# A change to a kernel

A Trainium2 kernel in raw Bass. Each change is traced through the code before it is run; then its result is given, and at the end why.

## The inputs

From the reference program:

~~~python
kernel_name = 'mk_hybrid_d1_jaxref_r8_e1bbb4'
~~~

The reference program's inputs, by name, type and shape:

~~~text
L0_attn_a_x: float32 [4, 512, 128]
L0_attn_a_Wq: float32 [128, 128]
L0_attn_a_bq: float32 [128]
L0_attn_a_Wk: float32 [128, 128]
L0_attn_a_bk: float32 [128]
L0_attn_a_Wv: float32 [128, 128]
L0_attn_a_bv: float32 [128]
L0_attn_a_Wo: float32 [128, 128]
L0_attn_a_bo: float32 [128]
L0_attn_b_Wqkv_w: float32 [3072, 128]
L0_attn_b_Wqkv_b: float32 [3072]
L0_attn_b_Wo_w: float32 [128, 1024]
L0_attn_b_Wo_b: float32 [128]
L0_attn_b_ghost: float32 [16]
L0_ffn_W_r: float32 [128, 128]
L0_ffn_W_k: float32 [128, 128]
L0_ffn_W_v: float32 [128, 128]
L0_ffn_mu_r: float32 [128]
L0_ffn_mu_k: float32 [128]
~~~

## The kernel

This version passes the check below. Parts that the changes do not touch are left out, as marked.

~~~python
from contextlib import ExitStack
import concourse.bass as bass
from concourse import mybir
F32 = mybir.dt.float32
F32R = mybir.dt.float32r
BF16 = mybir.dt.bfloat16
ALU = mybir.AluOpType
ACT = mybir.ActivationFunctionType
AX_X = mybir.AxisListType.X
P = 128
B = 4
S = 512
TILES = S // P
EPS = 1e-5
HEADS = 16
HD_A = P // HEADS
GROUP = 4
GROUPS = HEADS // GROUP
BLK = GROUP * HD_A
SCALE_A = HD_A ** -0.5
M_ROWS = 3 * BLK
HD_B = 64
PAIRS = HEADS // 2
SCALE_B = HD_B ** -0.5
CAUSAL = TILES * (TILES + 1) // 2 * P
ROW_AT = [P * i * (i + 1) // 2 for i in range(TILES + 1)]
COL_AT = [sum((TILES - k) * P for k in range(n)) for n in range(TILES + 1)]
UNITS = [(0,), (1,), (2, 3)]
def nth(b, per, n):
# ... lines 30 to 40 stand in the diff
    batch(B - 1, True, True, False)
    batch(B, True, False, False)
class Chip:
    def __init__(self, nc, ctx):
        self.nc, self.ctx = nc, ctx
    def sb(self, name, shape, dt=F32):
        return self.ctx.enter_context(self.nc.sbuf_tensor(name, shape, dt))
    def sems(self, *names):
        return [self.ctx.enter_context(self.nc.semaphore(n)) for n in names]
def memory(c):
    c.ps = c.ctx.enter_context(c.nc.psum_tensor("ps", [P, 8, 512], F32))
    c.x_res = c.sb("x_res", [P, B * TILES, P])
# ... lines 53 to 78 left out
    c.wr = c.sb("wr", [P, P])
    c.wk = c.sb("wk", [P, P])
    c.wv = c.sb("wv", [P, P])
    c.mu = c.sb("mu", [P, 2])
# ... lines 83 to 87 left out
    c.xn_hi = c.sb("xn_hi", [P, S], F32R)
    c.xn_lo = c.sb("xn_lo", [P, S], F32R)
    c.v_a = c.sb("v_a", [P, TILES, HEADS, BLK])
    c.q_stack = c.sb("q_stack", [P, GROUPS, S], F32R)
    c.k_group = c.sb("k_group", [P, S], F32R)
    c.stack = c.sb("stack", [P, 8, S], F32R)
    c.neg_max = c.sb("neg_max", [P, GROUP, TILES])
    c.max_cols = c.sb("max_cols", [P, TILES, BLK // 2, 2])
    c.probs = c.sb("probs", [P, 8, TILES * S])
    c.o_sb = c.sb("o_sb", [P, S])
# ... lines 98 to 103 stand in the diff
    c.sum_b = c.sb("sum_b", [P, HEADS, TILES])
    c.den_b = c.sb("den_b", [P, 2, TILES])
    c.inv_b = c.sb("inv_b", [P, 2, TILES])
    c.inv_wide = c.sb("inv_wide", [P, TILES, 2, HD_B])
    c.inv_chan = c.sb("inv_chan", [P, S])
def semaphores(c):
    c.first_loaded, c.ka_loaded, c.qa_loaded, c.va_loaded, c.x_loaded, c.boa_loaded, c.woa_loaded = c.sems(
        "first_loaded", "ka_loaded", "qa_loaded", "va_loaded", "x_loaded", "boa_loaded", "woa_loaded")
    c.wb_loaded, c.later_loaded, c.out_stored = c.sems("wb_loaded", "later_loaded", "out_stored")
    c.w_hi, c.w_lo, c.set_const, c.wb_scaled, c.wb_high, c.wb_low = c.sems(
        "w_hi", "w_lo", "set_const", "wb_scaled", "wb_high", "wb_low")
    c.ln_stats, c.ln_mean, c.ln_eps, c.ln_rstd, c.ln_xn, c.ln_turned = c.sems(
        "ln_stats", "ln_mean", "ln_eps", "ln_rstd", "ln_xn", "ln_turned")
    c.xn_hi_ok, c.xn_lo_ok, c.x_bias = c.sems(
        "xn_hi_ok", "xn_lo_ok", "x_bias")
    c.va_ps, c.va_ok, c.ka_ps, c.ka_hi, c.ka_lo, c.km_dve, c.km_act = c.sems(
        "va_ps", "va_ok", "ka_ps", "ka_hi", "ka_lo", "km_dve", "km_act")
    c.qa_ps, c.qa_hi, c.qa_lo, c.n_ps, c.n_max, c.m_hi = c.sems(
        "qa_ps", "qa_hi", "qa_lo", "n_ps", "n_max", "m_hi")
    c.m_lo, c.m_turned, c.m_set, c.t_ps, c.t_exp, c.oa_ps = c.sems(
        "m_lo", "m_turned", "m_set", "t_ps", "t_exp", "oa_ps")
    c.oa_sb, c.oa_turned, c.oa_inv, c.oa_tok, c.at_turned, c.at_sb = c.sems(
        "oa_sb", "oa_turned", "oa_inv", "oa_tok", "at_turned", "at_sb")
    c.woa_ps, c.a_added = c.sems(
        "woa_ps", "a_added")
    c.vb_ps, c.vb_ok, c.qb_ps, c.qb_hi, c.qb_lo, c.kb_ps = c.sems(
        "vb_ps", "vb_ok", "qb_ps", "qb_hi", "qb_lo", "kb_ps")
    c.kb_hi, c.kb_lo, c.s_ps, c.s_max, c.s_exp, c.xp_ps = c.sems(
        "kb_hi", "kb_lo", "s_ps", "s_max", "s_exp", "xp_ps")
    c.xp_act, c.xp_dve, c.den_ok, c.inv_ok, c.wide_ok, c.inv_turned = c.sems(
# ... lines 134 to 140 stand in the diff
        "r_tanh", "k_relu", "kact_ok", "v_ps", "gated_ok", "f_added")
def setup(c, d):
    raw = c.probs[:].rearrange("p s n -> p (s n)")
# ... lines 144 to 147 left out
    with c.nc.Block() as block:
        @block.sync
        def _(sp):
            sp.dma_start(c.x_res[:, 0:TILES, :], d["x"][0].rearrange("(t p) d -> p t d", p=P))\
              .then_inc(c.first_loaded, 16)
            sp.dma_start(raw_ka, d["wka"]).then_inc(c.ka_loaded, 16)
            sp.dma_start(raw_qa, d["wqa"]).then_inc(c.qa_loaded, 16)
            sp.dma_start(raw_va, d["wva"]).then_inc(c.va_loaded, 16)
            for b in range(1, B):
                sp.dma_start(c.x_res[:, b * TILES:(b + 1) * TILES, :],
                             d["x"][b].rearrange("(t p) d -> p t d", p=P)).then_inc(c.x_loaded, 16)
        @block.scalar
        def _(act):
            for dst, src in ((c.ident[:], d["ident"]), (c.bka[:], d["bka"]), (c.head_mask[:], d["head_mask"]),
                             (c.bqa[:], d["bqa"]), (c.bva[:], d["bva"].partition_broadcast(P))):
                act.dma_start(dst, src).then_inc(c.first_loaded, 16)
            act.dma_start(c.boa[:], d["boa"].partition_broadcast(P)).then_inc(c.boa_loaded, 16)
            act.dma_start(c.woa[:], d["woa"]).then_inc(c.woa_loaded, 16)
            act.wait_ge(c.first_loaded, 6 * 16)
        @block.vector
        def _(dve):
            n = 0
            for hi, lo, w, loaded in ((c.wka_hi[:], c.wka_lo[:], raw_ka, c.ka_loaded),
                                      (c.wqa_hi[:], c.wqa_lo[:], raw_qa, c.qa_loaded),
                                      (c.wva_hi[:], c.wva_lo[:], raw_va, c.va_loaded)):
                dve.wait_ge(loaded, 16)
                dve.tensor_copy(hi, w).then_inc(c.w_hi, 1)
                n += 1
                dve.wait_ge(c.w_hi, n)
                dve.tensor_tensor(lo, w, hi.bitcast(F32), ALU.subtract).then_inc(c.w_lo, 1)
        @block.gpsimd
        def _(pool):
# ... lines 180 to 188 stand in the diff
    for dst, src in ((c.v_b[:].rearrange("p t n -> p (t n)")[:, 0:3 * HEADS * HD_B], d["wb"]),
                     (c.causal[:], d["causal"]), (c.bqkb[:], d["bqkb"])):
        sp.dma_start(dst, src).then_inc(c.wb_loaded, 16)
    for dst, src in ((c.wr[:], d["wr"]), (c.wk[:], d["wk"]), (c.wv[:], d["wv"]), (c.mu[:], d["mu"]),
# ... lines 193 to 195 left out
        sp.dma_start(dst, src).then_inc(c.later_loaded, 16)
        n += 16
    sp.wait_ge(c.later_loaded, n)
def split_later_weights(c, pool):
    raw = c.v_b[:].rearrange("p t n -> p (t n)")
    n_q = HEADS * HD_B
    pool.wait_ge(c.wb_loaded, 3 * 16)
    pool.tensor_scalar(raw[:, 0:n_q], raw[:, 0:n_q], SCALE_B, None, ALU.mult).then_inc(c.wb_scaled, 1)
    pool.tensor_scalar(c.bqkb[:, 0, :], c.bqkb[:, 0, :], SCALE_B, None, ALU.mult).then_inc(c.wb_scaled, 1)
# ... lines 205 to 207 left out
    for n in range(3):
# ... lines 209 to 211 left out
        pool.tensor_tensor(c.wb_lo[:, w], raw[:, w], c.wb_hi[:, w].bitcast(F32), ALU.subtract)\
            .then_inc(c.wb_low, 1)
def ln_statistics(c, dve, l, b):
    k = l * B + b
    for t in range(TILES):
        dve.bn_stats(c.stats[:, t, :], c.x_res[:, bass.ds(b * TILES + t, 1), :]
                     .rearrange("p a d -> p (a d)")).then_inc(c.ln_stats, 1)
    dve.wait_ge(c.ln_eps, k)
    dve.wait_ge(c.ln_stats, nth(k, TILES, TILES))
    dve.memset(c.ln_carry[:], 0.0)
    for t in range(TILES):
        dve.bn_aggr(c.mean_var[:, t, :], c.stats[:, t, :]).then_inc(c.ln_mean, 1)
def ln_normalise(c, dve, l, b):
    k = l * B + b
    dve.wait_ge(c.ln_rstd, k + 1)
    dve.wait_ge(c.ln_turned, k)
    for t in range(TILES):
        dve.tensor_scalar(c.xn[:, t, :], c.x_res[:, bass.ds(b * TILES + t, 1), :]
                          .rearrange("p a d -> p (a d)"), c.mean_var[:, t, 0:1], c.rstd[:, t:t + 1],
                          ALU.subtract, ALU.mult).then_inc(c.ln_xn, 1)
def ln_pool(c, pool, l, b):
    k = l * B + b
    pool.wait_ge(c.ln_mean, nth(k, TILES, TILES))
    pool.tensor_tensor(c.var_eps[:], c.mean_var[:, :, 1], c.eps[:], ALU.add).then_inc(c.ln_eps, 1)
    pool.wait_ge(c.ln_eps, k + 1)
    pool.wait_ge(c.ln_xn, nth(k, TILES, 0))
    pool.tensor_tensor(c.rstd[:], c.var_eps[:], c.minus_half[:], ALU.pow).then_inc(c.ln_rstd, 1)
def ln_tensor(c, pe, l, b, bank):
    k = l * B + b
    for t in range(TILES):
        pe.wait_ge(c.ln_xn, nth(k, TILES, t + 1))
        mm = pe.transpose(c.ps[:, bank, t * P:(t + 1) * P], c.xn[:, t, :], c.ident[:])
    mm.then_inc(c.ln_turned, 1)
# ... lines 245 to 249 left out
def add_bias(c, pool, l, b, bias):
    pool.wait_ge(c.ln_xn, nth(l * B + b, TILES, TILES))
# ... lines 252 to 257 stand in the diff
    HALVES = HEADS * 2
    def k_stack(g, j):
        return c.stack[:, GROUP * (g % 2) + j, :]
    def q_stack(g):
# ... lines 262 to 268 stand in the diff
            def project_k(b, g):
                three_passes(pe, ps[:, 7, :], (c.wka_hi[:, g % GROUPS, :], c.wka_lo[:, g % GROUPS, :]), (c.xn_hi[:], c.xn_lo[:]))\
# ... lines 271 to 275 left out
            def project_values(b):
                pe.wait_ge(c.qa_lo, nth(b, GROUPS, 3))
                for t in range(TILES):
                    tok = slice(t * P, (t + 1) * P)
                    mm = three_passes(pe, ps[:, 7, tok], (c.xn_hi[:, tok], c.xn_lo[:, tok]),
                                      (c.wva_hi[:], c.wva_lo[:]))
                mm.then_inc(c.va_ps, 1)
# ... lines 283 to 294 left out
            def turn_maxima(b, g):
                pe.wait_ge(c.m_lo, nth(b, GROUPS, g + 1))
                for qt in range(TILES):
                    mm = pe.transpose(ps[0:BLK, 7, qt * P:(qt + 1) * P],
                                      c.max_cols[:, qt, :, :].rearrange("p a b -> p (a b)"), c.ident[:])
                mm.then_inc(c.m_turned, 1)
            def scores_turned(b, g, i):
# ... lines 302 to 307 left out
                mm = pe.matmul(ps[:, 2 + 2 * (half % 2) + kt % 2, :], k_stack(g, j)[:, kt * P:(kt + 1) * P],
                               q_stack(g), start=True, stop=True)
                if kt % 2 == 1:
                    mm.then_inc(c.t_ps, 1)
            def times_values(b, g, kt):
# ... lines 313 to 316 left out
                for j in range(GROUP):
                    mm = pe.matmul(ps[BLK * j:BLK * (j + 1), 6, :], c.v_a[:, kt, (GROUP * g + j) % HEADS, :],
                                   probs(g, j)[:, kt * S:(kt + 1) * S], start=(kt == 0), stop=(kt == TILES - 1))
                if kt == TILES - 1:
                    mm.then_inc(c.oa_ps, 1)
            def turn_output(b, g):
                pe.wait_ge(c.oa_sb, nth(b, GROUPS, g + 1))
                for qt in range(TILES):
                    mm = pe.transpose(ps[:, 7, qt * P:(qt + 1) * P], c.o_sb[:, qt * P:(qt + 1) * P], c.ident[:])
                mm.then_inc(c.oa_turned, 1)
            def turn_batch(b):
                pe.wait_ge(c.oa_tok, nth(b, GROUPS, 0))
                for t in range(TILES):
                    mm = pe.transpose(ps[:, 7, t * P:(t + 1) * P], c.a_tok[:, t, :], c.ident[:])
                mm.then_inc(c.at_turned, 1)
            def output_product(b):
                pe.wait_ge(c.at_sb, nth(b, 1, 0))
                for t in range(TILES):
                    mm = pe.matmul(ps[:, 7, t * P:(t + 1) * P], c.a_chan[:, t * P:(t + 1) * P], c.woa[:],
                                   start=True, stop=True)
                mm.then_inc(c.woa_ps, 1)
            def step(b, s, prev, own, more):
# ... lines 339 to 345 left out
                for i in range(16):
# ... lines 347 to 350 left out
                    if i == maxima_at:
# ... lines 352 to 355 left out
                        else:
                            pe.wait_ge(c.qa_lo, nth(b, GROUPS, s + 1))
                            if s == 3:
                                pe.wait_ge(c.a_added, nth(b, 1, 0))
# ... lines 360 to 363 left out
                    if own and more and s == 3 and i == 4:
                        pe.wait_ge(c.m_set, nth(b, GROUPS, s))
                        ln_tensor(c, pe, 0, b + 1, 7)
                    if i == output_at:
                        if own and more and s == 3:
# ... lines 369 to 379 left out
                        project_q(b, s + 1)
                    if (own if s >= 2 else prev) and i in VALUES_AT:
# ... lines 382 to 387 stand in the diff
                        turn_batch(b)
                if prev and not own and s == 2:
                    output_product(b)
            ln_tensor(c, pe, 0, 0, 7)
            pe.wait_ge(c.xn_lo_ok, 1)
            project_k(-1, 4)
# ... lines 394 to 402 stand in the diff
                rows = slice(BLK, 2 * BLK)
                dve.wait_ge(c.ka_hi, nth(b, GROUPS, g + 1))
                dve.scalar_tensor_tensor(out=c.k_group[rows, :], in0=ps[rows, 7, :], scalar=c.bka[rows, g % GROUPS:g % GROUPS + 1],
                                         in1=c.k_group[rows, :].bitcast(F32), op0=ALU.add, op1=ALU.subtract)\
                   .then_inc(c.ka_lo, 1)
            def q_low(b, g):
                rows = slice(2 * BLK, 3 * BLK)
                dve.wait_ge(c.qa_hi, nth(b, GROUPS, g + 1))
                dve.scalar_tensor_tensor(out=q_stack(g)[rows, :], in0=ps[rows, 7, :],
                                         scalar=c.bqa[rows, g % GROUPS:g % GROUPS + 1], in1=q_stack(g)[rows, :].bitcast(F32),
                                         op0=ALU.add, op1=ALU.subtract).then_inc(c.qa_lo, 1)
            def mask_keys(b, g):
                dve.wait_ge(c.ka_lo, nth(b, GROUPS, g + 1))
                dve.wait_ge(c.t_ps, nth(b, HALVES, 8 * (g - 2) + 2))
                dve.tensor_scalar(k_stack(g, 0), c.k_group[:].bitcast(F32), c.head_mask[:, 0:1], None,
                                  ALU.mult).then_inc(c.km_dve, 1)
# ... lines 419 to 426 left out
            def split_maxima(b, g):
# ... lines 428 to 432 left out
                dve.tensor_tensor(c.max_cols[:, :, 0:GROUP, 1], nm, c.max_cols[:, :, 0:GROUP, 0],
                                  ALU.subtract).then_inc(c.m_lo, 1)
            def divide(b, g):
                at = BLK * (g % GROUPS)
                o = ps[:, 7, :].rearrange("p (t j d) -> p t j d", t=TILES, j=GROUP)
                dve.wait_ge(c.oa_turned, nth(b, GROUPS, g + 1))
                dve.reciprocal(c.inv_a[:], o[:, :, :, HD_A]).then_inc(c.oa_inv, 1)
                dve.wait_ge(c.oa_inv, nth(b, GROUPS, g + 1))
                if g == 0:
                    dve.wait_ge(c.at_turned, nth(b, 1, 0))
                dve.tensor_tensor(c.a_tok[:, :, at:at + BLK].rearrange("p t (j d) -> p t j d", j=GROUP),
                                  o[:, :, :, 0:HD_A],
                                  c.inv_a[:].rearrange("p t (j a) -> p t j a", a=1)
                                  .broadcast_to([P, TILES, GROUP, HD_A]), ALU.mult).then_inc(c.oa_tok, 1)
            def keep_values(b):
                dve.wait_ge(c.va_ps, nth(b, 1, 1))
                dve.wait_ge(c.oa_ps, nth(b, GROUPS, 0))
                dve.tensor_tensor(c.v_a[:, :, :, 0:HD_A],
                                  ps[:, 7, :].rearrange("p (t h d) -> p t h d", t=TILES, h=HEADS),
                                  c.bva[:].rearrange("p (a h d) -> p a h d", a=1, h=HEADS)
                                  .broadcast_to([P, TILES, HEADS, HD_A]), ALU.add).then_inc(c.va_ok, 1)
            def add_output(b):
                dve.wait_ge(c.woa_ps, nth(b, 1, 0))
                dve.wait_ge(c.x_bias, nth(b, 1, 0))
                x_b = c.x_res[:, bass.ds((b - 1) * TILES, TILES), :]
                dve.tensor_tensor(x_b, ps[:, 7, :].rearrange("p (t d) -> p t d", t=TILES), x_b, ALU.add)\
                   .then_inc(c.a_added, 1)
            def input_low(b):
                dve.wait_ge(c.xn_hi_ok, b + 1)
                dve.tensor_tensor(c.xn_lo[:], ps[:, 7, :], c.xn_hi[:].bitcast(F32), ALU.subtract)\
                   .then_inc(c.xn_lo_ok, 1)
            ln_statistics(c, dve, 0, 0)
            ln_normalise(c, dve, 0, 0)
            input_low(0)
            k_low(-1, 4)
            mask_keys(-1, 4)
            q_low(-1, 4)
# ... lines 470 to 477 stand in the diff
                    following = s < 3 or more
                    for i in range(16):
                        maximum(b, s, i)
                        if i == (7 if s == 3 else 5) and (prev or s == 3):
                            divide(b, s - 3)
                        if i == (11 if s == 3 else 8) and following:
                            k_low(b, s + 1)
                        if s < 3 and i == 14:
                            q_low(b, s + 1)
                            mask_keys(b, s + 1)
                        if prev and s == 3 and i == 0:
                            add_output(b)
                        if more and s == 2 and i == 13:
                            ln_statistics(c, dve, 0, b + 1)
                        if more and s == 3 and i == 1:
                            ln_normalise(c, dve, 0, b + 1)
                        if more and s == 3 and i == 5:
                            input_low(b + 1)
                    if more and s == 3:
                        q_low(b, s + 1)
                        mask_keys(b, s + 1)
# ... lines 499 to 505 stand in the diff
                act.wait_ge(c.ka_ps, nth(b, GROUPS, g + 1))
                act.wait_ge(c.km_dve, nth(b, GROUPS, g))
# ... lines 508 to 517 left out
            def mask_keys(b, g, j):
                act.wait_ge(c.ka_lo, nth(b, GROUPS, g + 1))
                act.wait_ge(c.t_ps, nth(b, HALVES, 8 * (g - 2) + 2 * j + 2))
                act.activation(k_stack(g, j), c.k_group[:].bitcast(F32), ACT.Copy, scale=c.head_mask[:, j:j + 1])\
                   .then_inc(c.km_act, 1)
            def set_maxima(b, g):
                act.wait_ge(c.m_turned, nth(b, GROUPS, g + 1))
                act.activation(c.q_stack[M_ROWS:P, g % GROUPS, :], ps[0:BLK, 7, :], ACT.Copy).then_inc(c.m_set, 1)
            def exponentials(b, g, n):
# ... lines 527 to 530 left out
                at = 2 + 2 * (half % 2)
                col = 2 * (n % 2) * S
                act.activation(probs(g, n // 2)[:, col:col + 2 * S].rearrange("p (k n) -> p k n", k=2),
                               ps[:, at:at + 2, :], ACT.Exp, scale=SCALE_A).then_inc(c.t_exp, 1)
            def keep_output(b, g):
                act.wait_ge(c.oa_ps, nth(b, GROUPS, g + 1))
                act.wait_ge(c.oa_turned, nth(b, GROUPS, g))
                act.activation(c.o_sb[:], ps[:, 6, :], ACT.Copy).then_inc(c.oa_sb, 1)
            def keep_turned(b):
                act.wait_ge(c.at_turned, nth(b, 1, 0))
                act.activation(c.a_chan[:], ps[:, 7, :], ACT.Copy).then_inc(c.at_sb, 1)
            def input_high(b):
                act.wait_ge(c.ln_turned, b + 1)
                act.wait_ge(c.qa_ps, nth(b, GROUPS, 0))
                act.wait_ge(c.va_ps, nth(b, 1, 0))
                act.activation(c.xn_hi[:], ps[:, 7, :], ACT.Copy).then_inc(c.xn_hi_ok, 1)
            input_high(0)
            k_high(-1, 4)
# ... lines 549 to 554 stand in the diff
                    last = own if s >= 1 else prev
                    if before:
                        exponentials(b, s - 2, 6)
                    if last:
                        set_maxima(b, s - 1)
                    if before:
                        exponentials(b, s - 2, 7)
                    for n in range(6):
                        if own and n < 2:
# ... lines 564 to 569 stand in the diff
                            k_high(b, s + 1)
                        if following and n == (5 if s == 3 else 3):
                            q_high(b, s + 1)
                    if prev and s == 2:
                        keep_turned(b)
                    if following:
# ... lines 576 to 582 stand in the diff
        @block.gpsimd
        def _(pool):
            ln_pool(c, pool, 0, 0)
            pool.wait_ge(c.boa_loaded, 16)
# ... lines 587 to 599 stand in the diff
    def p_at(p, a):
        at = (2 * (p % 2) + a) * CAUSAL
        return flat[:, at:at + CAUSAL]
    def pt_at(p, a):
        at = (4 + 2 * (p % 2) + a) * CAUSAL
        return flat[:, at:at + CAUSAL]
    def out_at(p):
        at = 8 * CAUSAL + (p % PAIRS) * S
        return flat[:, at:at + S]
# ... lines 609 to 619 left out
    with nc.Block() as block:
        @block.tensor
        def _(pe):
# ... lines 623 to 626 left out
            def scores(b, p, i):
# ... lines 628 to 638 left out
                for a in range(2):
                    mm = pe.matmul(ps[:, 2 * (i % 2) + a, i * P:w], c.ident_bf[:], c.causal_bf[:],
                                   start=False, stop=True)
                mm.then_inc(c.s_ps, 1)
            def turn(b, p, a, u):
                if u == 0:
                    pe.wait_ge(c.s_exp, nth(b, 2 * SCORES, 8 * p + 7 + a))
                if a == 0 and u < 2:
                    if p in VALUE_STEPS:
                        pe.wait_ge(c.vb_ok, nth(b, 2 * TILES, values_before_step(p + 1) - 1 + u))
                    if p == 2:
                        pe.wait_ge(c.b_added, nth(b, TILES, u - 1))
# ... lines 651 to 657 left out
                for kt in UNITS[u]:
                    for qt in range(kt, TILES):
                        at = ROW_AT[qt] + kt * P
                        mm = pe.transpose(ps[:, unit_bank(a, u), col:col + P], p_at(p, a)[:, at:at + P], c.ident[:])
                        col += P
                mm.then_inc(c.xp_ps, 1)
            def turn_reciprocals(b, p):
                pe.wait_ge(c.inv_sb, nth(b, PAIRS, p))
                pe.wait_ge(c.wide_ok, nth(b, PAIRS, p + 1))
                for qt in range(TILES):
                    mm = pe.transpose(ps[:, 7, qt * P:(qt + 1) * P],
                                      c.inv_wide[:, qt, :, :].rearrange("p a d -> p (a d)"), c.ident[:])
                mm.then_inc(c.inv_turned, 1)
            def times_values(b, p, kt):
# ... lines 672 to 677 left out
                for a in range(2):
                    h = (2 * p + a) % HEADS
                    mm = pe.matmul(ps[HD_B * a:HD_B * (a + 1), 6, kt * P:S], c.v_b[:, kt, h * HD_B:(h + 1) * HD_B],
                                   pt_at(p, a)[:, COL_AT[kt]:COL_AT[kt] + w],
                                   start=(kt == 0), stop=(kt == TILES - 1))
                if kt == TILES - 1:
                    mm.then_inc(c.ob_ps, 1)
            def project_values(b, p, n):
# ... lines 686 to 689 left out
                three_passes(pe, ps[:, 4 + n % 2, :], (c.xn_hi[:, tok], c.xn_lo[:, tok]),
                             (c.wb_hi[:, col:col + S], c.wb_lo[:, col:col + S])).then_inc(c.vb_ps, 1)
            def output_product(b, t, own):
# ... lines 693 to 696 left out
                else:
                    pe.wait_ge(c.b_added, nth(b, TILES, t - 5))
                for p in range(PAIRS):
                    mm = pe.matmul(ps[:, 4 + t % 2, 0:P], out_at(p)[:, t * P:(t + 1) * P],
                                   c.wob[:, p, :], start=(p == 0), stop=(p == PAIRS - 1))
                mm.then_inc(c.wob_ps, 1)
            def step(b, p, prev, own, more):
# ... lines 704 to 714 left out
                if ahead:
                    ln_tensor(c, pe, 2, b + 1, 7)
# ... lines 717 to 727 left out
                    project(p + 1, 1, 7, c.kb_ps)
# ... lines 729 to 734 stand in the diff
                    turn(b, p - 1, 1, 0)
# ... lines 736 to 754 left out
                    turn_reciprocals(b, p - 2)
# ... lines 756 to 764 stand in the diff
            pe.wait_ge(c.qb_lo, 1)
            project(PAIRS, 1, 7, c.kb_ps)
# ... lines 767 to 773 stand in the diff
                dve.wait_ge(hi_ready, nth(b, PAIRS, p + 1))
                dve.scalar_tensor_tensor(out=part(p, 2 * which + 1), in0=ps[:, 7, :],
                                         scalar=c.bqkb[:, which, p % PAIRS:p % PAIRS + 1], in1=part(p, 2 * which).bitcast(F32),
                                         op0=ALU.add, op1=ALU.subtract).then_inc(done, 1)
            def maxima(b, p, i):
                n = TILES * p + i
                at = 2 * (i % 2)
# ... lines 781 to 783 left out
                dve.tensor_reduce(c.neg_max_b[:, 2 * p:2 * p + 2, i], ps[:, at:at + 2, 0:(i + 1) * P], AX_X,
# ... lines 785 to 790 left out
            def reciprocals(b, p):
# ... lines 792 to 794 left out
                dve.tensor_tensor(c.den_b[:], c.sum_b[:, heads, :],
                                  c.ghost[:, heads].rearrange("p (a b) -> p a b", b=1)
                                  .broadcast_to([P, 2, TILES]), ALU.add).then_inc(c.den_ok, 1)
                dve.wait_ge(c.den_ok, nth(b, PAIRS, p + 1))
                dve.reciprocal(c.inv_b[:], c.den_b[:]).then_inc(c.inv_ok, 1)
            def finish(b, p):
# ... lines 801 to 804 left out
                dve.tensor_tensor(out_at(p), ps[:, 6, :], c.inv_chan[:], ALU.mult).then_inc(c.ob_sb, 1)
            def keep_values(b, n):
# ... lines 807 to 809 left out
                dve.tensor_tensor(c.v_b[:, kt, half * S:(half + 1) * S], ps[:, 4 + n % 2, :],
                                  c.bvb[:, half * S:(half + 1) * S], ALU.add).then_inc(c.vb_ok, 1)
            def add_output(b, t):
                dve.wait_ge(c.wob_ps, nth(b, TILES, t - 3))
                dve.wait_ge(c.x_bias, B + b)
                x_t = c.x_res[:, bass.ds((b - 1) * TILES + t, 1), :].rearrange("p a d -> p (a d)")
                dve.tensor_tensor(x_t, ps[:, 4 + t % 2, 0:P], x_t, ALU.add).then_inc(c.b_added, 1)
            def input_low(b):
                dve.wait_ge(c.xn_hi_ok, B + b + 1)
                dve.tensor_tensor(c.xn_lo[:], ps[:, 7, :], c.xn_hi[:].bitcast(F32), ALU.subtract)\
                   .then_inc(c.xn_lo_ok, 1)
            def step(b, p, prev, own, more):
# ... lines 822 to 855 left out
                if more and p + 2 == PAIRS:
                    ln_normalise(c, dve, 2, b + 1)
# ... lines 858 to 863 stand in the diff
            ln_statistics(c, dve, 2, 0)
            ln_normalise(c, dve, 2, 0)
            input_low(0)
# ... lines 867 to 875 stand in the diff
                act.wait_ge(ps_ready, nth(b, PAIRS, p + 1))
# ... lines 877 to 890 left out
            def copy_turned(b, p, a):
                act.wait_ge(c.xp_ps, nth(b, 3 * HEADS, 6 * p + 3 * a + 1))
                act.wait_ge(c.ob_ps, nth(b, PAIRS, p - 1))
                act.activation(pt_at(p, a)[:, 0:S], ps[:, unit_bank(a, 0), :], ACT.Copy).then_inc(c.xp_act, 1)
            def reciprocal_rows(b, p):
                act.wait_ge(c.inv_turned, nth(b, PAIRS, p + 1))
                act.wait_ge(c.ob_sb, nth(b, PAIRS, p))
                act.activation(c.inv_chan[:], ps[:, 7, :], ACT.Copy).then_inc(c.inv_sb, 1)
            def input_high(b):
                act.wait_ge(c.ln_turned, 2 * B + b + 1)
                act.wait_ge(c.vb_ps, nth(b, 2 * TILES, 0))
                act.wait_ge(c.kb_ps, nth(b, PAIRS, 0))
                act.activation(c.xn_hi[:], ps[:, 7, :], ACT.Copy).then_inc(c.xn_hi_ok, 1)
            def step(b, p, prev, own, more):
# ... lines 905 to 907 left out
                ahead = more and p + 1 == PAIRS
# ... lines 909 to 912 left out
                if ahead:
# ... lines 914 to 919 stand in the diff
                    high(b, p + 1, 1, c.kb_ps, c.kb_hi)
# ... lines 921 to 930 left out
                if own:
# ... lines 932 to 944 stand in the diff
                pool.wait_ge(c.inv_ok, nth(b, PAIRS, p + 1))
                pool.wait_ge(c.inv_turned, nth(b, PAIRS, p))
                pool.tensor_tensor(c.inv_wide[:], c.inv_b[:].rearrange("p a (t d) -> p t a d", d=1)
                                   .broadcast_to([P, TILES, 2, HD_B]),
                                   c.zero[:].rearrange("p (a b d) -> p a b d", a=1, b=1)
                                   .broadcast_to([P, TILES, 2, HD_B]), ALU.add).then_inc(c.wide_ok, 1)
            ln_pool(c, pool, 2, 0)
            add_bias(c, pool, 2, 0, c.bob)
# ... lines 953 to 958 stand in the diff
                            ln_pool(c, pool, 2, b + 1)
# ... lines 960 to 1069 stand in the diff
        memory(c)
# ... lines 1071 to 1079 stand in the diff
    from concourse.bass_utils import run_bass_kernel_spmd
    a = {k: np.asarray(v) for k, v in inputs.items()}
# ... lines 1082 to 1088 left out
    block, at = rows // BLK, rows % BLK
    head_mask = np.stack([np.where(block < 3, at // HD_A == j, at // 2 == j) for j in range(GROUP)], axis=1)
# ... lines 1091 to 1114 left out
~~~

## The check

Each version is built for the chip and then run in the instruction-level simulator with its race detector on. The run must end, and the outputs must be finite and agree with the reference within bounds. A version can fail by a data race, a semaphore race, a deadlock, NaN or inf, wrong values, a read of memory that it has not written, or a refusal by the build. The simulator fills memory that was never written with NaN and refuses most reads of bytes that still belong to an earlier tile.

## Change 1, to the kernel above

~~~diff
--- before.py
+++ after.py
@@ -30,11 +30,6 @@
     count = b * per + n
     return max(count, 0) if isinstance(b, int) else count
 def each_batch(engine, batch):
-    batch(0, False, True)
-    with engine.Fori(1, B) as b:
-        batch(b, True, True)
-    batch(B, True, False)
-def each_batch_ahead(engine, batch):
     batch(0, False, True, True)
     with engine.Fori(1, B - 1) as b:
         batch(b, True, True, True)
@@ -98,6 +93,7 @@
     c.inv_a = c.sb("inv_a", [P, TILES, GROUP])
     c.a_tok = c.sb("a_tok", [P, TILES, P])
     c.a_chan = c.sb("a_chan", [P, S])
+    c.xt = c.sb("xt", [P, S + 1])
     c.causal = c.sb("causal", [P, P])
     c.v_b = c.sb("v_b", [P, TILES, HEADS * HD_B])
     c.neg_max_b = c.sb("neg_max_b", [P, HEADS, TILES])
@@ -134,7 +130,6 @@
         "xp_act", "xp_dve", "den_ok", "inv_ok", "wide_ok", "inv_turned")
     c.inv_sb, c.ob_ps, c.ob_sb, c.wob_ps, c.b_added = c.sems(
         "inv_sb", "ob_ps", "ob_sb", "wob_ps", "b_added")
-    (c.xt_zero,) = c.sems("xt_zero")
     c.xt_ok, c.dx_ok, c.xr_ok, c.xk_ok, c.r_ps, c.k_ps = c.sems(
         "xt_ok", "dx_ok", "xr_ok", "xk_ok", "r_ps", "k_ps")
     c.r_tanh, c.k_relu, c.kact_ok, c.v_ps, c.gated_ok, c.f_added = c.sems(
@@ -180,9 +175,10 @@
             pool.memset(c.minus_half[:], -0.5).then_inc(c.set_const, 1)
             pool.memset(c.eps[:], EPS).then_inc(c.set_const, 1)
             pool.memset(c.zero[:], 0.0).then_inc(c.set_const, 1)
+            pool.memset(c.xt[:, 0:1], 0.0).then_inc(c.set_const, 1)
             pool.memset(c.max_cols[:], 0.0).then_inc(c.set_const, 1)
             pool.memset(c.v_a[:], 0.0).then_inc(c.set_const, 1)
-            pool.wait_ge(c.set_const, 5)
+            pool.wait_ge(c.set_const, 6)
             pool.memset(c.v_a[:, :, :, HD_A:HD_A + 1], 1.0).then_inc(c.set_const, 1)
 def later_loads(c, sp, d):
     n = 0
@@ -252,6 +248,123 @@
     x_b = c.x_res[:, bass.ds(b * TILES, TILES), :]
     pool.tensor_tensor(x_b, x_b, bias[:].rearrange("p (a d) -> p a d", a=1).broadcast_to([P, TILES, P]),
                        ALU.add).then_inc(c.x_bias, 1)
+class Mixing:
+    def __init__(self, c, f):
+        self.c, self.f, self.l = c, f, 2 * f + 1
+        if f == 0:
+            flat = c.v_b[:].rearrange("p t n -> p (t n)")
+            at = [n * S for n in range(7)]
+        else:
+            flat = c.probs[:].rearrange("p s n -> p (s n)")
+            at = [n * S for n in range(4)] + [8 * CAUSAL + (PAIRS + n) * S for n in range(3)]
+        self.dx, self.xr, self.xk, self.gated, self.relu_k, self.k_act, self.tanh_r = \
+            [flat[:, n:n + S] for n in at]
+    def norm_and_value(self, pe, b, prev=True, own=True):
+        c, ps, k = self.c, self.c.ps, self.f * B + b
+        if own:
+            pe.wait_ge(c.r_tanh, k)
+            ln_tensor(c, pe, self.l, b, 0)
+        if prev:
+            pe.wait_ge(c.kact_ok, k)
+            for t in range(TILES):
+                mm = pe.matmul(ps[:, 1, t * P:(t + 1) * P], self.k_act[:, t * P:(t + 1) * P], c.wv[:],
+                               start=True, stop=True)
+            mm.then_inc(c.v_ps, 1)
+    def key_and_receptance(self, pe, b):
+        c, ps, k = self.c, self.c.ps, self.f * B + b
+        pe.wait_ge(c.gated_ok, k)
+        pe.wait_ge(c.xk_ok, k + 1)
+        pe.matmul(ps[:, 1, :], c.wk[:], self.xk, start=True, stop=True).then_inc(c.k_ps, 1)
+        pe.wait_ge(c.xr_ok, k + 1)
+        pe.wait_ge(c.xt_ok, k + 1)
+        for t in range(TILES):
+            mm = pe.matmul(ps[:, 0, t * P:(t + 1) * P], self.xr[:, t * P:(t + 1) * P], c.wr[:],
+                           start=True, stop=True)
+        mm.then_inc(c.r_ps, 1)
+    def statistics(self, dve, b):
+        if self.f == 0:
+            dve.wait_ge(self.c.a_added, b + 1)
+        else:
+            dve.wait_ge(self.c.b_added, TILES * (b + 1))
+        ln_statistics(self.c, dve, self.l, b)
+    def vector(self, dve, b, prev=True, own=True, more=True):
+        c, ps, k = self.c, self.c.ps, self.f * B + b
+        xt, dx, gated = c.xt, self.dx, self.gated
+        if own:
+            ln_normalise(c, dve, self.l, b)
+        if more:
+            self.statistics(dve, b + 1)
+        if own:
+            dve.wait_ge(c.xt_ok, k + 1)
+            dve.wait_ge(c.xr_ok, k)
+            dve.tensor_tensor(dx, xt[:, 1:S + 1], xt[:, 0:S], ALU.subtract).then_inc(c.dx_ok, 1)
+        if prev:
+            dve.wait_ge(c.r_tanh, k)
+            dve.wait_ge(c.v_ps, k)
+            dve.wait_ge(c.f_added, k - 1)
+            dve.scalar_tensor_tensor(out=gated, in0=self.tanh_r, scalar=1.0, in1=ps[:, 1, :],
+                                     op0=ALU.add, op1=ALU.mult).then_inc(c.gated_ok, 1)
+        if own:
+            dve.wait_ge(c.dx_ok, k + 1)
+            dve.wait_ge(c.k_ps, k)
+            dve.scalar_tensor_tensor(out=self.xk, in0=dx, scalar=c.mu[:, 1:2], in1=xt[:, 0:S],
+                                     op0=ALU.mult, op1=ALU.add).then_inc(c.xk_ok, 1)
+            dve.wait_ge(c.r_ps, k)
+            dve.scalar_tensor_tensor(out=self.xr, in0=dx, scalar=c.mu[:, 0:1], in1=xt[:, 0:S],
+                                     op0=ALU.mult, op1=ALU.add).then_inc(c.xr_ok, 1)
+        if prev:
+            dve.wait_ge(c.gated_ok, k)
+            x_b = c.x_res[:, (b - 1) * TILES:b * TILES, :]
+            dve.scalar_tensor_tensor(out=x_b, in0=gated.rearrange("p (t d) -> p t d", t=TILES),
+                                     scalar=0.5, in1=x_b, op0=ALU.mult, op1=ALU.add).then_inc(c.f_added, 1)
+    def keep_input(self, act, b):
+        c, ps, k = self.c, self.c.ps, self.f * B + b
+        act.wait_ge(c.ln_turned, self.l * B + b + 1)
+        act.wait_ge(c.xr_ok, k)
+        act.activation(c.xt[:, 1:S + 1], ps[:, 0, :], ACT.Copy).then_inc(c.xt_ok, 1)
+    def activations(self, act, b):
+        c, ps, k = self.c, self.c.ps, self.f * B + b
+        act.wait_ge(c.k_ps, k + 1)
+        act.wait_ge(c.kact_ok, k)
+        act.activation(self.relu_k, ps[:, 1, :], ACT.Relu).then_inc(c.k_relu, 1)
+        act.wait_ge(c.k_relu, k + 1)
+        act.wait_ge(c.v_ps, k)
+        act.activation(self.k_act, self.relu_k, ACT.Square).then_inc(c.kact_ok, 1)
+        act.wait_ge(c.r_ps, k + 1)
+        act.wait_ge(c.gated_ok, k)
+        act.activation(self.tanh_r, ps[:, 0, :], ACT.Tanh, scale=0.5).then_inc(c.r_tanh, 1)
+    def pool(self, pool, b):
+        ln_pool(self.c, pool, self.l, b)
+    def store(self, sp, out, batches):
+        for b in batches:
+            sp.wait_ge(self.c.f_added, self.f * B + b + 1)
+            sp.dma_start(out[b].rearrange("(t p) d -> p t d", p=P),
+                         self.c.x_res[:, b * TILES:(b + 1) * TILES, :]).then_inc(self.c.out_stored, 16)
+def last_mixing(c, f, out):
+    mix, last = Mixing(c, f), B - 1
+    with c.nc.Block() as block:
+        @block.tensor
+        def _(pe):
+            mix.norm_and_value(pe, last)
+            mix.key_and_receptance(pe, last)
+            mix.norm_and_value(pe, B, own=False)
+        @block.vector
+        def _(dve):
+            mix.statistics(dve, last)
+            mix.vector(dve, last, more=False)
+            mix.vector(dve, B, own=False, more=False)
+        @block.scalar
+        def _(act):
+            mix.keep_input(act, last)
+            mix.activations(act, last)
+        @block.gpsimd
+        def _(pool):
+            mix.pool(pool, last)
+        if out is not None:
+            @block.sync
+            def _(sp):
+                mix.store(sp, out, (B - 2, B - 1))
+                sp.wait_ge(c.out_stored, B * 16)
 def attention_a(c, d):
     nc, ps = c.nc, c.ps
     MAXIMA = HEADS * TILES
@@ -262,7 +375,9 @@
         return c.q_stack[:, g % GROUPS, :]
     def probs(g, j):
         return c.probs[:, GROUP * (g % 2) + j, :]
+    mix = Mixing(c, 0)
     VALUES_AT = (5, 8, 12, 15)
+    MIX_AT = (6, 11)
     with nc.Block() as block:
         @block.tensor
         def _(pe):
@@ -382,6 +497,10 @@
                         times_values(b, s - 2, VALUES_AT.index(i))
                     if own and s == 1 and i == 15:
                         project_values(b)
+                    if not own and i == MIX_AT[0]:
+                        mix.norm_and_value(pe, s, prev=s > 0)
+                    if not own and i == MIX_AT[1]:
+                        mix.key_and_receptance(pe, s)
                     if prev and s == 2 and i == 15:
                         if own:
                             pe.wait_ge(c.qa_lo, nth(b, GROUPS, 4))
@@ -394,9 +513,11 @@
             project_q(-1, 4)
             pe.wait_ge(c.woa_loaded, 16)
             def batch(b, prev, own, more):
+                if not own:
+                    pe.wait_ge(c.later_loaded, 8 * 16)
                 for s in range(GROUPS if own else GROUPS - 1):
                     step(b, s, prev, own, more)
-            each_batch_ahead(pe, batch)
+            each_batch(pe, batch)
         @block.vector
         def _(dve):
             def k_low(b, g):
@@ -470,8 +591,12 @@
             dve.wait_ge(c.x_loaded, (B - 1) * 16)
             def batch(b, prev, own, more):
                 if not own:
-                    for g in (-3, -2, -1):
-                        divide(b, g)
+                    dve.wait_ge(c.later_loaded, 8 * 16)
+                    dve.wait_ge(c.wb_low, 3)
+                    mix.statistics(dve, 0)
+                    for s in range(3):
+                        divide(b, s - 3)
+                        mix.vector(dve, s, prev=s > 0, more=s < 2)
                     add_output(b)
                     return
                 for s in range(GROUPS):
@@ -499,7 +624,7 @@
                     split_maxima(b, s)
                     if s == 1:
                         keep_values(b)
-            each_batch_ahead(dve, batch)
+            each_batch(dve, batch)
         @block.scalar
         def _(act):
             def k_high(b, g):
@@ -549,6 +674,8 @@
             q_high(-1, 4)
             mask_keys(-1, 4, 1)
             def batch(b, prev, own, more):
+                if not own:
+                    act.wait_ge(c.wb_low, 3)
                 for s in range(GROUPS if own else GROUPS - 1):
                     following = own and (s < 3 or more)
                     before = own if s >= 2 else prev
@@ -564,6 +691,10 @@
                             mask_keys(b, s, n + 2)
                         if last:
                             exponentials(b, s - 1, n)
+                        if not own and n == 1:
+                            mix.keep_input(act, s)
+                        if not own and n == 4:
+                            mix.activations(act, s)
                         if following and s == 3 and n == 0:
                             input_high(b + 1)
                         if following and n == (3 if s == 3 else 1):
@@ -576,7 +707,7 @@
                         mask_keys(b, s + 1, 1)
                     if before:
                         keep_output(b, s - 2)
-            each_batch_ahead(act, batch)
+            each_batch(act, batch)
         @block.sync
         def _(sp):
             later_loads(c, sp, d)
@@ -587,13 +718,17 @@
             add_bias(c, pool, 0, 0, c.boa)
             split_later_weights(c, pool)
             def batch(b, prev, own, more):
+                if not own:
+                    for s in range(3):
+                        mix.pool(pool, s)
                 if more:
                     ln_pool(c, pool, 0, b + 1)
                     add_bias(c, pool, 0, b + 1, c.boa)
-            each_batch_ahead(pool, batch)
-def attention_b(c):
+            each_batch(pool, batch)
+def attention_b(c, out):
     nc, ps = c.nc, c.ps
     SCORES = PAIRS * TILES
+    mix = Mixing(c, 1)
     flat = c.probs[:].rearrange("p s n -> p (s n)")
     def part(p, which):
         return c.stack[:, 4 * (p % 2) + which, :]
@@ -729,6 +864,8 @@
                 if ahead:
                     pe.wait_ge(c.xn_lo_ok, B + b + 2)
                     project(p + 1, 0, 7, c.qb_ps)
+                if not own and p > 0:
+                    mix.key_and_receptance(pe, p - 1)
                 if own:
                     scores(b, p, 2)
                 if turns:
@@ -756,9 +893,13 @@
                 if own and p in VALUE_STEPS:
                     for n in (0, 1):
                         project_values(b, p, values_before_step(p) + n)
+                if not own:
+                    mix.norm_and_value(pe, p, prev=p > 0)
                 if prev and p == 2:
                     for t in range(TILES):
                         output_product(b, t, own)
+                if not own and p == 2:
+                    mix.key_and_receptance(pe, p)
             ln_tensor(c, pe, 2, 0, 7)
             pe.wait_ge(c.xn_lo_ok, B + 1)
             project(PAIRS, 0, 7, c.qb_ps)
@@ -767,7 +908,7 @@
             def batch(b, prev, own, more):
                 for p in range(PAIRS if own else 3):
                     step(b, p, prev, own, more)
-            each_batch_ahead(pe, batch)
+            each_batch(pe, batch)
         @block.vector
         def _(dve):
             def low(b, p, which, hi_ready, done):
@@ -858,6 +999,8 @@
                 if own and p in VALUE_STEPS:
                     for n in (0, 1):
                         keep_values(b, values_before_step(p) + n)
+                if not own:
+                    mix.vector(dve, p, prev=p > 0, more=p < 2)
                 if prev and p == 2:
                     for t in range(TILES):
                         add_output(b, t)
@@ -867,9 +1010,11 @@
             low(-1, PAIRS, 0, c.qb_hi, c.qb_lo)
             low(-1, PAIRS, 1, c.kb_hi, c.kb_lo)
             def batch(b, prev, own, more):
+                if not own:
+                    mix.statistics(dve, 0)
                 for p in range(PAIRS if own else 3):
                     step(b, p, prev, own, more)
-            each_batch_ahead(dve, batch)
+            each_batch(dve, batch)
         @block.scalar
         def _(act):
             def high(b, p, which, ps_ready, done):
@@ -914,6 +1059,8 @@
                     input_high(b + 1)
                 if turns:
                     copy_turned(b, p - 1, 0)
+                if not own and p > 0:
+                    mix.activations(act, p - 1)
                 if own:
                     exponentials(b, p, 1)
                 if following:
@@ -932,13 +1079,20 @@
                     exponentials(b, p, 3)
                 if ahead:
                     reciprocal_rows(b, p - 2)
+                if not own:
+                    mix.keep_input(act, p)
+                if not own and p == 2:
+                    mix.activations(act, p)
             input_high(0)
             high(-1, PAIRS, 0, c.qb_ps, c.qb_hi)
             high(-1, PAIRS, 1, c.kb_ps, c.kb_hi)
             def batch(b, prev, own, more):
-                for p in range(PAIRS if own else 2):
+                for p in range(PAIRS if own else 3):
                     step(b, p, prev, own, more)
-            each_batch_ahead(act, batch)
+            each_batch(act, batch)
+        @block.sync
+        def _(sp):
+            mix.store(sp, out, (0, 1))
         @block.gpsimd
         def _(pool):
             def widen(b, p):
@@ -953,6 +1107,9 @@
             def batch(b, prev, own, more):
                 if prev:
                     widen(b, -1)
+                if not own:
+                    for p in range(3):
+                        mix.pool(pool, p)
                 if own:
                     for p in range(PAIRS - 1):
                         if more and p == PAIRS - 3:
@@ -960,110 +1117,7 @@
                         widen(b, p)
                 if more:
                     add_bias(c, pool, 2, b + 1, c.bob)
-            each_batch_ahead(pool, batch)
-def channel_mixing(c, f, out):
-    nc, ps = c.nc, c.ps
-    l = 2 * f + 1
-    xt, dx, xr, xk, relu_k, k_act, tanh_r, gated = [c.probs[:, n // 2, S * 2 * (n % 2):S * 2 * (n % 2) + S + 1]
-                                                    for n in range(8)]
-    dx, xr, xk, relu_k, k_act, tanh_r, gated = [tile[:, 0:S] for tile in (dx, xr, xk, relu_k, k_act, tanh_r, gated)]
-    with nc.Block() as block:
-        @block.tensor
-        def _(pe):
-            def batch(b, prev, own, more):
-                k = f * B + b
-                if own:
-                    pe.wait_ge(c.xt_ok, k)
-                    ln_tensor(c, pe, l, b, 0)
-                if prev:
-                    pe.wait_ge(c.kact_ok, k)
-                    pe.wait_ge(c.xk_ok, k)
-                    for t in range(TILES):
-                        mm = pe.matmul(ps[:, 3, t * P:(t + 1) * P], k_act[:, t * P:(t + 1) * P], c.wv[:],
-                                       start=True, stop=True)
-                    mm.then_inc(c.v_ps, 1)
-                if own:
-                    pe.wait_ge(c.xk_ok, k + 1)
-                    pe.wait_ge(c.k_relu, k)
-                    pe.matmul(ps[:, 2, :], c.wk[:], xk, start=True, stop=True).then_inc(c.k_ps, 1)
-                    pe.wait_ge(c.xr_ok, k + 1)
-                    pe.wait_ge(c.r_tanh, k)
-                    for t in range(TILES):
-                        mm = pe.matmul(ps[:, 1, t * P:(t + 1) * P], xr[:, t * P:(t + 1) * P], c.wr[:],
-                                       start=True, stop=True)
-                    mm.then_inc(c.r_ps, 1)
-            each_batch_ahead(pe, batch)
-        @block.vector
-        def _(dve):
-            dve.memset(xt[:, 0:1], 0.0).then_inc(c.xt_zero, 1)
-            dve.wait_ge(c.xt_zero, f + 1)
-            ln_statistics(c, dve, l, 0)
-            def batch(b, prev, own, more):
-                k = f * B + b
-                if own:
-                    ln_normalise(c, dve, l, b)
-                if more:
-                    ln_statistics(c, dve, l, b + 1)
-                if own:
-                    dve.wait_ge(c.xt_ok, k + 1)
-                    dve.tensor_tensor(dx, xt[:, 1:S + 1], xt[:, 0:S], ALU.subtract).then_inc(c.dx_ok, 1)
-                if prev:
-                    dve.wait_ge(c.r_tanh, k)
-                    dve.wait_ge(c.v_ps, k)
-                    if own:
-                        dve.wait_ge(c.ln_xn, nth(l * B + b, TILES, TILES))
-                    else:
-                        dve.wait_ge(c.f_added, k - 1)
-                    dve.scalar_tensor_tensor(out=gated, in0=tanh_r, scalar=1.0, in1=ps[:, 3, :],
-                                             op0=ALU.add, op1=ALU.mult).then_inc(c.gated_ok, 1)
-                if own:
-                    dve.wait_ge(c.dx_ok, k + 1)
-                    dve.wait_ge(c.k_ps, k)
-                    dve.scalar_tensor_tensor(out=xk, in0=dx, scalar=c.mu[:, 1:2], in1=xt[:, 0:S],
-                                             op0=ALU.mult, op1=ALU.add).then_inc(c.xk_ok, 1)
-                    dve.wait_ge(c.r_ps, k)
-                    dve.scalar_tensor_tensor(out=xr, in0=dx, scalar=c.mu[:, 0:1], in1=xt[:, 0:S],
-                                             op0=ALU.mult, op1=ALU.add).then_inc(c.xr_ok, 1)
-                if prev:
-                    dve.wait_ge(c.gated_ok, k)
-                    x_b = c.x_res[:, bass.ds((b - 1) * TILES, TILES), :]
-                    dve.scalar_tensor_tensor(out=x_b, in0=gated.rearrange("p (t d) -> p t d", t=TILES),
-                                             scalar=0.5, in1=x_b, op0=ALU.mult, op1=ALU.add).then_inc(c.f_added, 1)
-            each_batch_ahead(dve, batch)
-        @block.scalar
-        def _(act):
-            def batch(b, prev, own, more):
-                k = f * B + b
-                if own:
-                    act.wait_ge(c.ln_turned, l * B + b + 1)
-                    act.wait_ge(c.xr_ok, k)
-                    act.activation(xt[:, 1:S + 1], ps[:, 0, :], ACT.Copy).then_inc(c.xt_ok, 1)
-                    act.wait_ge(c.k_ps, k + 1)
-                    act.activation(relu_k, ps[:, 2, :], ACT.Relu).then_inc(c.k_relu, 1)
-                    act.wait_ge(c.k_relu, k + 1)
-                    act.wait_ge(c.v_ps, k)
-                    act.activation(k_act, relu_k, ACT.Square).then_inc(c.kact_ok, 1)
-                    act.wait_ge(c.r_ps, k + 1)
-                    act.wait_ge(c.gated_ok, k)
-                    act.activation(tanh_r, ps[:, 1, :], ACT.Tanh, scale=0.5).then_inc(c.r_tanh, 1)
-            each_batch_ahead(act, batch)
-        @block.gpsimd
-        def _(pool):
-            ln_pool(c, pool, l, 0)
-            def batch(b, prev, own, more):
-                if more:
-                    ln_pool(c, pool, l, b + 1)
-            each_batch_ahead(pool, batch)
-        if out is not None:
-            @block.sync
-            def _(sp):
-                def batch(b, prev, own, more):
-                    if prev:
-                        sp.wait_ge(c.f_added, f * B + b)
-                        sp.dma_start(out[bass.ds(b - 1, 1), :, :].rearrange("a (t p) d -> p (a t) d", p=P),
-                                     c.x_res[:, bass.ds((b - 1) * TILES, TILES), :]).then_inc(c.out_stored, 16)
-                each_batch_ahead(sp, batch)
-                sp.wait_ge(c.out_stored, B * 16)
+            each_batch(pool, batch)
 def build(nc, d, out):
     with ExitStack() as ctx:
         c = Chip(nc, ctx)
@@ -1071,9 +1125,9 @@
         semaphores(c)
         setup(c, d)
         attention_a(c, d)
-        channel_mixing(c, 0, None)
-        attention_b(c)
-        channel_mixing(c, 1, out)
+        last_mixing(c, 0, None)
+        attention_b(c, out)
+        last_mixing(c, 1, out)
 def kernel(**inputs):
     import numpy as np
     import concourse.bacc as bacc
~~~

### Trace

1. Hunks in order.
   - Old `each_batch` is removed and `each_batch_ahead` takes its name.
   - New SBUF `xt` [P,513].
   - Semaphore `xt_zero` goes. Setup gains a memset of `xt[:,0:1]`, and the `set_const` wait goes from 5 to 6.
   - `Mixing` and `last_mixing` are added. f=0 tiles lie in `v_b`, f=1 tiles in `probs`; banks 0 and 1.
   - `attention_a` tail (b=B): mixing of batches 0, 1, 2 on PE at i=6 and 11, on ACT at n=1 and 4, on DVE and Pool; waits on `later_loaded` and `wb_low`.
   - `attention_b` tail: the same for f=1, the ACT range goes 2 to 3, and SP stores batches 0 and 1.
   - `channel_mixing` is removed. `build` calls `last_mixing`.

2. Setup count. Memsets before the wait: minus_half, eps, zero, xt, max_cols, v_a = 6, which equals the new wait. Column 0 of `xt` is never written again, since `keep_input` writes `1:S+1`. Growth is 2052 bytes; the total cannot be formed, as lines are left out.

3. f=0 tiles: offsets 0..3072 step 512, ending at 3584, inside `v_b`'s 4096 columns. `v_b` also holds raw weights in 0..3072, which Pool reads. Could `dx` overwrite them early? DVE and ACT both `wait_ge(c.wb_low, 3)`, the last reader's increment. PE only reads these tiles, behind `xk_ok`, `xr_ok` and `kact_ok`. `wk`, `wr`, `wv`, `mu`: PE and DVE wait `later_loaded` 128. The list shows four names and hides the rest; `wob`, `bob`, `bvb`, `ghost` would make eight, but that line is left out.

4. f=1 tiles: `CAUSAL` = 1280. dx, xr, xk, gated occupy 0..2048; the other three are 10240+4096=14336 to 15872, below 16384 and above `out_at` (ends 14336). Does 0..2048 still hold live `p_at`? Even pairs own 0..2560, odd pairs 2560..5120. Tail step 0 turns pair -1 (odd). Pair 6 was turned one step earlier, and the DVE's own part of the tail step precedes `mix.vector`. The copies that order this on DVE are left out; `xp_dve` is named for them.

5. Bank 0, batch k. The transpose waits `r_tanh >= k`; `keep_input` reads it and gives `xt_ok`; the receptance matmul waits `xt_ok >= k+1`; tanh reads it and gives `r_tanh`. Closed cycle.
   Bank 1: key matmul waits `gated_ok >= k`; relu reads; value matmul waits `kact_ok`, which follows `k_relu`; DVE reads after `v_ps` and gives `gated_ok`. Closed too. Every matmul there has start and stop set, so nothing accumulates across them.

6. First use of these banks. In `attention_a` DVE reads the maxima there, and the first transpose waits `ln_xn >= 17`, raised by DVE later. In `attention_b` ACT exponentials also read banks 0..3. Is PE held behind them? `turn` with p=-1, b=4, a=1 waits `s_exp >= 256-8+8 = 256`, all of them, and stands before `norm_and_value(0)`. Ordered.

7. SBUF reuse inside the mixing. `xt` rewrite waits `xr_ok >= k`; `xk` rewrite `k_ps >= k`; `xr` rewrite `r_ps >= k`; `dx` rewrite `xr_ok >= k`; `relu_k` waits `kact_ok`; `k_act` waits `v_ps`; `tanh_r` waits `gated_ok`; `gated` waits `f_added >= k-1`. The removed `ln_xn` wait guarded the old normalise read of `x_res`; now the `xt_ok` wait implies `ln_turned`, hence `ln_xn`. Same-engine reads after writes have waits (`dx_ok`, `gated_ok`, `k_relu`), as the Trainium skill's Vector engine page demands: DRAIN does not make them safe.

8. Layer-norm counts. l=1 gives k=4..6 in the tail and 7 in `last_mixing(0)`; l=3 gives 12..14 and 15. `statistics(s)` for f=0 waits `a_added >= s+1`. Before the tail it is 3 (added at s=3, i=0), and s reaches at most 2. `last_mixing` waits 4, given by tail `add_output(B)`. For f=1 the waits are 4, 8, 12, with 12 reached before the tail, then 16. Pool follows with `ln_mean` and `ln_xn` at matching values.

9. Deadlock in the `attention_a` tail. DVE: `divide(s-3)` then `vector(s)`. PE must run `turn_output(s-3)` no later than i=6. `output_at` is left out; DVE divides at i=5 in ordinary steps, and the output branch is printed before the mixing branch, so 6 would still do. ACT at s=0: `keep_input` after exponentials 0 and 1, `activations` after exponential 4. Receptance at i=11 needs `xt_ok`, not `activations`, and exponential 4 needs scores that PE issues without `r_tanh`. At s=2: `turn_batch` at i=15 waits `oa_tok >= 16`, given by `divide(-1)`, which precedes `vector(2)`. DVE reaches `add_output` after `vector(2)`, which needs only PE i=6 and ACT and Pool work before it. No cycle.

10. Deadlock in the `attention_b` tail. PE: norm(0); key(0), norm(1); key(1), norm(2), output products, key(2). `vector(2)` waits `k_ps` and `r_ps >= 6`, given by key(1), so it does not need key(2). The product at t=2 waits `b_added >= 13`, from DVE `add_output(0)` after `vector(2)`; that needs `v_ps` from norm(2), already issued. `key_and_receptance(2)` waits `xk_ok >= 7`, given in `vector(2)`. ACT activations(0) in step 1 need key(0), early in PE step 1. Pool's `widen(b,-1)` precedes `mix.pool(0)` and waits `inv_turned` for pair -2, from PE step 0.

11. ACT now enters step p=2 with own=False. Would `reciprocal_rows(b, 0)` wait for `inv_turned` 33 for ever? The printed call is under `if ahead`, false here. Another call stands in omitted lines 921 to 930. `turns` must already be false at p=1 in the passing tail, but a guard for p=2 cannot be read. PE and DVE already run that step with own=False. Left as a residual risk.

12. Stores. SP in `attention_b` waits `f_added` 5 and 6, given in tail `vector(1)` and `vector(2)`. `last_mixing(1)` waits 7 and 8, then `out_stored >= 64`: four DMAs of 16. Full total, so no partial count is relied on. Updates: f=0 adds batches 0, 1 in the tail, 2, 3 in `last_mixing(0)`, complete before layer 2.

13. Arithmetic is as before: tanh(0.5r)+1 times value, times 0.5, with mu columns 1 and 0 unchanged. `scalar_tensor_tensor` takes one PSUM input.

14. Weighing. No printed line gives a fault. The riskiest new access is f=1's write of `dx` over `probs` and its use of banks 0 and 1 in the attention tail; `s_exp >= 256` before the turn closes the bank side. What remains is hidden guards (ACT step 2, the count of 8 loads, `output_at`). The forecast is that the version passes.

Verdict before the run: it passes the check (chance of passing: 83 in 100).

### Result

The version passed the check.

## Why change 1 passed

A near version failed with a data race:

~~~text
RaceCondition: Single-core race (core 0)
READ(mu) without proper synchronization with prior op WRITE(mu) that updates later_loaded to 64, but this READ only waited on later_loaded >= 0. The prior op is SDMA packets on HWDGE queue of SP (qSPDynamicHW) engines 0,1,2,3,4,5,6,7,8,9,10,11,12,13,14,15 (#13 on engine 0).
Prior Instruction I-3374 :  SP DMACopy out=[dt.float32@mu_set:[[2, 128], [1, 2]]] in=[dt.float32@in_mu_set:[[2, 128], [1, 2]]] queue=qSPDynamicHW mode=Copy oob_is_err=True cce_op=AluOpType.bypass single_packet=False ant_dge_precooked=True  update:S[later_loaded]+=16
[cut]
~~~

From that version to this one:

~~~diff
--- before.py
+++ after.py
@@ -514,4 +514,6 @@
             pe.wait_ge(c.woa_loaded, 16)
             def batch(b, prev, own, more):
+                if not own:
+                    pe.wait_ge(c.later_loaded, 8 * 16)
                 for s in range(GROUPS if own else GROUPS - 1):
                     step(b, s, prev, own, more)
@@ -590,4 +592,6 @@
             def batch(b, prev, own, more):
                 if not own:
+                    dve.wait_ge(c.later_loaded, 8 * 16)
+                    dve.wait_ge(c.wb_low, 3)
                     mix.statistics(dve, 0)
                     for s in range(3):
@@ -671,4 +675,6 @@
             mask_keys(-1, 4, 1)
             def batch(b, prev, own, more):
+                if not own:
+                    act.wait_ge(c.wb_low, 3)
                 for s in range(GROUPS if own else GROUPS - 1):
                     following = own and (s < 3 or more)
@@ -859,6 +865,6 @@
                     pe.wait_ge(c.xn_lo_ok, B + b + 2)
                     project(p + 1, 0, 7, c.qb_ps)
-                if not own:
-                    mix.norm_and_value(pe, p, prev=p > 0)
+                if not own and p > 0:
+                    mix.key_and_receptance(pe, p - 1)
                 if own:
                     scores(b, p, 2)
@@ -889,8 +895,10 @@
                         project_values(b, p, values_before_step(p) + n)
                 if not own:
-                    mix.key_and_receptance(pe, p)
+                    mix.norm_and_value(pe, p, prev=p > 0)
                 if prev and p == 2:
                     for t in range(TILES):
                         output_product(b, t, own)
+                if not own and p == 2:
+                    mix.key_and_receptance(pe, p)
             ln_tensor(c, pe, 2, 0, 7)
             pe.wait_ge(c.xn_lo_ok, B + 1)
@@ -1052,4 +1060,6 @@
                 if turns:
                     copy_turned(b, p - 1, 0)
+                if not own and p > 0:
+                    mix.activations(act, p - 1)
                 if own:
                     exponentials(b, p, 1)
@@ -1072,4 +1082,5 @@
                 if not own:
                     mix.keep_input(act, p)
+                if not own and p == 2:
                     mix.activations(act, p)
             input_high(0)
~~~

The change moves batches 0 to 2 of the first mixing from its own Block into `attention_a`'s tail. Before, its reads of `mu`, `wk`, `wr` and `wv` came after a Block that held `later_loads`, whose last line is `sp.wait_ge(c.later_loaded, n)`. Now SP's loads and the mixing share one Block, so the reads need a wait that puts them behind the loads.

The near version has none on DVE or PE. Its message names a READ of `mu` that waited on `later_loaded >= 0`, against SP's DMA that brings the semaphore to 64. `mu` is fourth in the load list, and 4 x 16 = 64. The reader is cut off; likely it is DVE's `scalar=c.mu[:, 1:2]`, the first read of `mu` in `vector`.

This version puts `dve.wait_ge(c.later_loaded, 8 * 16)` before the DVE mixing and the same wait on PE before `wk`, `wr` and `wv`. The rule comes from the message and the Trainium skill's DMA page: a reader must wait for the completion count, and where several DMAs share a semaphore a partial count does not show which has landed. The wait asks for 128. That eight loads make up 128 rests partly on omitted lines.

`wb_low >= 3` on DVE and ACT likewise orders writes over `v_b` after Pool's reads of the raw weights; no printed run shows that race. Chip: not run.

The trace in hindsight. Step 3 decided it: it names `mu`, `wk`, `wr` and `wv`, the 128 wait on PE and DVE, and `wb_low`. It does not say that the old Block boundary did this work, and step 14 ranks another access as the riskiest.

False in step 7: the removed `ln_xn` wait "guarded the old normalise read of `x_res`". It stood just before the write of `gated`, as the alternative to `dve.wait_ge(c.f_added, k - 1)`, so it stood in for that wait on the reuse of `gated`.

Recounted and right: 17, 256, 13, 33, 64, 14336 and 15872.

Steps 3, 4, 9, 10 and 11 rest in part on omitted lines (load list, DVE copies, `output_at`, guards). The pass settles, for the simulator only, that at least eight loads are made (with fewer the wait for 128 would never end), and that `output_at` and ACT's third tail step do no harm.

To carry over. When work moves from a later Block into the Block that issues its DMA loads, list every loaded tensor it reads and check that on each reading engine the first read comes behind a wait for the full count of the shared load semaphore, its own or that of an engine it has waited for since.
